# A change to a kernel

A Trainium2 kernel in raw Bass for eight cores. Each change is traced through the code before it is run; then its result is given, and at the end why.

## The inputs

From the reference program:

~~~python
kernel_name = 'mk_flamingo_gated_d2_seqx_r4_2a418d'
~~~

The reference program's inputs, by name, type and shape, before any split over the cores:

~~~text
x: float32 [8, 100, 256]
ctx_768: float32 [8, 361, 192]
mask_BxS2_bk0: bool [8, 361]
g_xattn: float32 [2]
g_ffn: float32 [2]
L0_xattn_Wq: float32 [256, 512]
L0_xattn_Wk: float32 [192, 512]
L0_xattn_Wv: float32 [192, 512]
L0_xattn_Wo: float32 [512, 256]
L0_xattn_bo: float32 [256]
L0_ffn_wf: float32 [256, 256]
L0_ffn_uf: float32 [256, 256]
L0_ffn_bf: float32 [256]
L0_ffn_wi: float32 [256, 256]
L0_ffn_ui: float32 [256, 256]
L0_ffn_bi: float32 [256]
L0_ffn_wc: float32 [256, 256]
L0_ffn_uc: float32 [256, 256]
L0_ffn_bc: float32 [256]
L0_ffn_wo: float32 [256, 256]
L0_ffn_uo: float32 [256, 256]
L0_ffn_bo: float32 [256]
L0_ffn_in_c: float32 [256]
L1_xattn_ln_x_g: float32 [192]
L1_xattn_ln_x_b: float32 [192]
L1_xattn_ln_l_g: float32 [256]
L1_xattn_ln_l_b: float32 [256]
L1_xattn_qn_g: float32 [64]
L1_xattn_kn_g: float32 [64]
L1_xattn_Wq: float32 [256, 256]
L1_xattn_Wkv: float32 [512, 192]
L1_xattn_Wlkv: float32 [512, 256]
L1_xattn_Wo: float32 [256, 256]
L1_xattn_bo: float32 [256]
L1_ffn_router_w: float32 [32, 256]
L1_ffn_router_bias: float32 [32]
L1_ffn_gate_w: float32 [32, 128, 256]
L1_ffn_up_w: float32 [32, 128, 256]
L1_ffn_down_w: float32 [32, 256, 128]
L1_ffn_sgate_w: float32 [512, 256]
L1_ffn_sup_w: float32 [512, 256]
L1_ffn_sdown_w: float32 [256, 512]
~~~

## The kernel

This version passes the check below. Parts that the changes do not touch are left out, as marked.

~~~python
import concourse.bass as bass
from concourse import mybir
from contextlib import ExitStack
NCORES = 8
NB = 8
S = 100
D = 256
KD = D // 128
C = 192
CR = C - 128
L = 361
LE = L + 1
LT = 3
LP = LT * 128
LR = L - 2 * 128
H0 = 8
H1 = 4
DH = 64
I0 = H0 * DH
I1 = H1 * DH
NK1 = LP + S
NE = 32
NSH = 4
GROUP = 4
NGROUPS = (NSH + NE) // GROUP
PART = GROUP * D
EARLY_GROUPS = 2
HALVES = 5
BIG = 1e30
HEADS0 = NB * H0
LNX_G, LNX_B, LNL_G, LNL_B, QN_G, KN_G, IN_C, BF, BI, BC = 0, 2, 4, 6, 8, 9, 10, 12, 14, 16
NCOLS = 18
WF_, WI_, WC_, OVER_CELL, WO_, UO_ = 0, 1, 2, 3, 6, 7
class Jobs:
# ... lines 35 to 40 left out
        for n, (key, kind) in enumerate(seq):
# ... lines 42 to 49 left out
    def bank(self, key):
        return self.banks[self.at[key]]
    def done(self, key):
        return self.at[key] + 1
    def emptied(self, key):
        return self.count[key]
    def before(self, key):
        at = self.at[key]
        same = [n for n in range(at) if self.banks[n] is self.banks[at]]
        return self.left[same[-1]] if same else None
def build(nc, x, consts_in, ctx, ctx_t, mask, rows, w0, wo0, wffn, wlat, wctx, wo1, wrt, wmoe, ident_in, out):
    F = mybir.dt.float32
    R = mybir.dt.float32r
    BF16 = mybir.dt.bfloat16
    ALU = mybir.AluOpType
    ACT = mybir.ActivationFunctionType
    AX = mybir.AxisListType
    with ExitStack() as stack, ExitStack() as early, ExitStack() as late:
        def sb(name, shape, dt=F, where=stack):
            return where.enter_context(nc.sbuf_tensor(name, shape, dt))
        def sem(name):
            return stack.enter_context(nc.semaphore(name))
        ident = sb("ident", [128, 128])
        ROWS = 4 + NE
        consts = sb("consts", [128, ROWS + NCOLS + NB])
        rowb, colv, ownb = consts[:, 0:ROWS], consts[:, ROWS:ROWS + NCOLS], consts[:, ROWS + NCOLS:ROWS + NCOLS + NB]
        gains = sb("gains", [128, 4])
        half_bias = sb("half_bias", [128, 4])
        qk_gain = sb("qk_gain", [128, 1])
        unit = sb("unit", [128, 1])
        nhalf = sb("nhalf", [128, 16])
        twos = sb("twos", [1, S])
        bo_row = sb("bo_row", [1, D])
        onesb = sb("onesb", [1, S], BF16)
        mask8 = sb("mask8", [1, L], mybir.dt.uint8)
        maskb = sb("maskb", [1, NK1], BF16)
        bob = sb("bob", [S, 2, D])
        X = sb("X", [S, NB, D])
        Xo = sb("Xo", [S, D])
        XN0 = sb("XN0", [S, 2, D])
        XN1 = sb("XN1", [S, 2, D])
        bn = sb("bn", [S, 6])
        MV = sb("MV", [S, 4, NB, 2])
        RS = sb("RS", [S, 4, NB])
        P = sb("P", [S, 3, 512])
        PTs = sb("PTs", [128, 2, 4 * S])
        nmax = sb("nmax", [S, HEADS0 + H1])
        esum = sb("esum", [S, HEADS0 + H1])
        spare = sb("spare", [128, 2, I0])
        osb = spare[0:S, :, :]
        inverse, inverse_t = spare[0:S, 0, :], spare[:, 1, 0:4 * S]
        oTh = sb("oTh", [128, 2, 4, S], R)
        oTl = sb("oTl", [128, 2, 4, S], R)
        WF = sb("WF", [128, 8, KD, D])
        xT2 = sb("xT2", [128, 2, KD, S])
        xT2o = sb("xT2o", [128, KD, S])
        cell2 = sb("cell2", [128, 2, KD, S])
        gate_fi = sb("gate_fi", [128, 2 * KD, S])
        gate_c = sb("gate_c", [128, KD, S])
        kept = sb("kept", [128, KD, S])
        entered = sb("entered", [128, KD, S])
        Wlat = sb("Wlat", [128, KD, 3 * I1])
        Wctx = sb("Wctx", [128, 2, 2 * I1])
        Wo1 = sb("Wo1", [128, KD, D])
        Wrt = sb("Wrt", [128, KD, NE])
        kT1 = sb("kT1", [128, KD, NK1])
        V1 = sb("V1", [128, LT + 1, I1])
        scratch = sb("scratch", [128, D])
        bnc = sb("bnc", [128, LT, 6])
        mvc = sb("mvc", [128, LT, 2])
        rstdc = sb("rstdc", [128, LT])
        ssk = sb("ssk", [128, LT * H1])
        rk = sb("rk", [128, LT * H1])
        def chunks(ap, k):
            return ap.rearrange("p (k n) -> p k n", k=k)
        w_raw = [sb(f"w_raw{i}", [128, 3 * PART]) for i in range(EARLY_GROUPS)]
        HALF = KD * I0 // 2
        raw_k, raw_v, raw_q = (w_raw[0][:, i * KD * I0:(i + 1) * KD * I0] for i in range(3))
        def half_of(slot, i):
            return chunks(slot[:, i * HALF:(i + 1) * HALF], KD)
        def in_slot1(lo, n, k):
            return chunks(w_raw[1][:, lo:lo + n], k)
        ctok = in_slot1(0, LT * C, LT)
        cval = in_slot1(LT * C, 2 * LP, 2)
        kraw = in_slot1(LT * C + 2 * LP, LT * I1, LT)
        ksq = in_slot1(LT * C + 2 * LP + LT * I1, LT * I1, LT)
        W0H = sb("W0H", [128, 3, KD, I0], R, early)
        Wq0L = sb("Wq0L", [128, KD, I0], R, early)
# ... lines 138 to 148 left out
        def in_parts(i):
            return [sb(f"{n}{i}", [128, KD, GROUP * 128], R, late) for n in ("wH", "wL")]
# ... lines 151 to 158 left out
        sqs = osb[:, 1, :]
        ssq = sb("ssq", [S, 2 * H1], F, late)
        rq = sb("rq", [S, 2 * H1], F, late)
        qkn = osb[:, 0, :]
        qT1 = sb("qT1", [128, KD, S], F, late)
        P1last = sb("P1last", [S, 512], F, late)
        PT1late = sb("PT1late", [128, 2, 4 * S], F, late)
        P1 = [P[:, h, :] for h in range(H1 - 1)] + [P1last[:, :]]
        PT1 = [PTs[:, h, :] for h in range(2)] + [PT1late[:, h, :] for h in range(2)]
        o1T = sb("o1T", [128, KD, S], F, late)
# ... lines 169 to 178 left out
        late.close()
        bank = [stack.enter_context(nc.psum_tensor(f"bank{i}", [128, 512], F)) for i in range(8)]
        SLOT = [0, 2, 3, 4, 1, 0, 2, 3, 4]
        def part(g, p):
            return w_raw[SLOT[g]][:, p * PART:(p + 1) * PART]
        names = ["ld_x", "ld_xrest", "ld_small", "ld_wv", "ld_wo", "ld_ctok", "ld_l1", "ld_wf", "ld_mask", "stored",
                 "init",
                 "link",
                 "plink",
                 "tanh_g", "whi", "zeroed", "biased", "k_split", "q_split", "wv_split", "wo_split", "ct_high", "ct_split",
                 "st0", "rs0", "xn0", "st1", "rs1", "xn1",
                 "j1", "e1a", "e1v", "h1",
                 "scored", "maxed", "expd", "ptd", "pt_a", "pt_v", "pvd", "recd", "normed", "oth", "otl",
                 "celld", "own_x", "own_t",
                 "cst", "crs", "cnd", "kss", "knd", "mask_set",
                 "hx_done", "thd", "st2", "rs2", "z2d", "ztd", "zt_a", "zt_v", "qkd", "vd", "sqd", "qss", "rqd", "qknd", "qtd", "vcd", "vc_a", "vc_v",
                 "qktd", "qt_a", "kt_a", "v_a", "scored1", "maxed1", "expd1", "ptd1", "pt1_a", "pt1_v", "pvd1", "ot_a", "wod1", "st3", "rs3", "y3d", "ytd", "yt_v", "yt_a",
                 "logd", "lsub", "lexp", "w_done",
                 "w_high", "w_low", "gate_d", "up_d", "sild", "hidd", "htd", "ht_a", "downd", "summed"]
        sems = {n: sem(n) for n in names}
        (ld_x, ld_xrest, ld_small, ld_wv, ld_wo, ld_ctok, ld_l1, ld_wf, ld_mask, stored, init, link, plink,
         tanh_g, whi, zeroed, biased, k_split, q_split, wv_split, wo_split, ct_high, ct_split, st0, rs0, xn0, st1, rs1, xn1, j1, e1a, e1v, h1,
         scored, maxed, expd, ptd, pt_a, pt_v, pvd, recd, normed, oth, otl, celld, own_x, own_t, cst, crs, cnd, kss, knd, mask_set,
         hx_done, thd, st2, rs2, z2d, ztd, zt_a, zt_v, qkd, vd, sqd, qss, rqd, qknd, qtd, vcd, vc_a, vc_v, qktd, qt_a, kt_a, v_a,
         scored1, maxed1, expd1, ptd1, pt1_a, pt1_v, pvd1, ot_a, wod1, st3, rs3, y3d, ytd, yt_v, yt_a,
         logd, lsub, lexp, w_done, w_high, w_low, gate_d, up_d, sild, hidd, htd, ht_a, downd, summed) = (sems[n] for n in names)
        ld_ct = [sem("ld_ct0"), sem("ld_ct1")]
        ld_wk = [sem("ld_wk0"), sem("ld_wk1")]
        ld_wq = [sem("ld_wq0"), sem("ld_wq1")]
        ld_we = [sem(f"ld_we{g}") for g in range(NGROUPS)]
        ld_wd = [sem(f"ld_wd{g}") for g in range(5, NGROUPS)]
        def around0(p, place):
            b, c = divmod(p, H0 // 2)
            n = b + 1
            first = [[("v", b, 2)], [("xt", n), ("wo", b - 1)], [("v", n, 0), ("x1", b - 1)], [("k", n, 1)]]
            if b % 2 == 0:
                second = [[("k", b, 2), ("q", b, 1)], [("k", b, 3), ("gc", b - 2)], [("k", n, 0), ("gf", b - 1)]]
            else:
                second = [[("k", b, 2), ("gc", b - 2)], [("k", b, 3), ("k", n, 0)], [("q", n, 0), ("gf", b - 1)]]
            if b == 0:
                first[1].append(second[1].pop(0))
# ... lines 220 to 230 left out
        FIRST0 = [("k", 0, 1), ("v", 0, 0), ("v", 0, 1)]
        AFTER0 = [("gc", NB - 2), ("kt", 0), ("kt", 1), ("wo", NB - 1), ("kt", 2)] + [(n, NB - 1) for n in ("x1", "gf", "gi", "gc")]
        def left_by(key):
            if key[0] == "v":
                return "dve" if key[2] == LT - 1 else "act"
            if key[0] in ("wo", "ct"):
                return "dve"
            return "act" if key[0] in ("ot", "x1", "gf", "gi", "gc", "kv", "kt") else "both"
        J1 = Jobs([bank[i] for i in (4, 5, 0, 1, 6)], [bank[1], bank[6], bank[0]], [bank[i] for i in (4, 5, 3)],
                  [(key, left_by(key)) for key in BEFORE0 + FIRST0 + [k for p in range(HEADS0 // 2) for i in range(2) for k in around0(p, i)] + AFTER0])
        SBANK = [bank[2], bank[3]]
        AHEAD = len(SBANK)
        SB1 = [bank[2], bank[3], bank[0], bank[1]]
        PB1 = [bank[4], bank[5], bank[6], bank[7]]
        ZT, YT = [bank[5], bank[7]], [bank[1], bank[3]]
        OB1, WB1 = [bank[2], bank[5]], [bank[0], bank[1], bank[3], bank[4]]
        GATE, UP, HT, TOTAL = [bank[4], bank[5]], [bank[6], bank[7]], [bank[0], bank[1]], bank[3]
        block = stack.enter_context(nc.Block())
        @block.sync
        def _(sp):
            def load_ct(b):
                s = b % 2
                if b >= 2:
                    sp.wait_ge(ct_split, b - 1)
                sp.dma_start(cT[:, s, :, :], chunks(ctx_t[b], KD)).then_inc(ld_ct[s], 16)
            def load_half(slot, g, i, done):
                sp.dma_start(slot[:, i * HALF:(i + 1) * HALF], w0[g, i]).then_inc(done[i], 16)
            def load_group(g):
                sp.dma_start(w_raw[SLOT[g]][:, :], wmoe[g, :, :]).then_inc(ld_we[g], 16)
            def load_down(g):
                sp.wait_ge(downd, g - 4)
                sp.dma_start(part(g, 2), wmoe[g, :, 2 * PART:3 * PART]).then_inc(ld_wd[g - 5], 16)
# ... lines 263 to 274 left out
            sp.dma_start(bob[:, 1, :], rows[2 * D:3 * D].partition_broadcast(S)).then_inc(ld_small, 16)
            sp.dma_start(bo_row[:, :], rows[D:2 * D].partition_broadcast(1)).then_inc(ld_small, 16)
            sp.dma_start(X[:, 2:NB, :], chunks(x[:, 2 * D:NB * D], NB - 2)).then_inc(ld_xrest, 16)
            load_ct(2)
# ... lines 279 to 291 left out
            for b in range(3, NB):
                load_ct(b)
            sp.wait_ge(j1, J1.done(("k", NB - 1, H0 // 2 - 1)))
            for g in range(1, 3):
                load_group(g)
            sp.wait_ge(j1, J1.done(("kt", LT - 1)))
            load_group(3)
            sp.wait_ge(vcd, LT)
            load_group(4)
            for g in range(5, NGROUPS):
# ... lines 302 to 311 left out
        def _(pool):
            chain = [0]
            def own_result(ins):
                chain[0] += 1
                ins.then_inc(plink, 1)
                pool.wait_ge(plink, chain[0])
            def power(dst, src, width):
                return pool.tensor_tensor(dst, src, nhalf[0:dst.shape[0], 0:width], ALU.pow)
            pool.memset(nhalf[:, :], -0.5).then_inc(init, 1)
            pool.memset(unit[:, :], 1.0).then_inc(init, 1)
            pool.memset(onesb[:, :], 1.0).then_inc(init, 1)
            pool.memset(twos[:, :], 2.0).then_inc(init, 1)
            def split_ct1():
                pool.wait_ge(ld_ct[1], 16)
                pool.wait_ge(ct_split, 1)
                own_result(pool.tensor_tensor(cTs[0][:, 1, :, :], cT[:, 1, :, :], unit[:, 0:1].unsqueeze(2).broadcast_to([128, 2, LE]), ALU.mult))
                pool.tensor_tensor(cTs[1][:, 1, :, :], cT[:, 1, :, :], cTs[0][:, 1, :, :].bitcast(F), ALU.subtract).then_inc(ct_split, 1)
            pool.wait_ge(init, 4)
            def power0(b):
                pool.wait_ge(st0, b + 1)
                power(RS[:, 0, b:b + 1], MV[:, 0, b, 1:2], 1).then_inc(rs0, 1)
            def power1(b):
                pool.wait_ge(st1, b + 1)
                power(RS[:, 1, b:b + 1], MV[:, 1, b, 1:2], 1).then_inc(rs1, 1)
# ... lines 336 to 350 left out
            def choose_x(b):
                pool.wait_ge(e1v, J1.emptied(("wo", b))[1])
                choose(Xo[:, :], X[:, b, :], b, own_x)
            def choose_t(b):
                pool.wait_ge(e1a, J1.emptied(("x1", b))[1])
                choose(xT2o[:, :, :], xT2[:, b % 2, :, :], b, own_t)
            power0(0)
# ... lines 358 to 374 left out
            for b in range(NB):
                ahead = b % 2 == 0 and b + 2 < NB
                if b:
                    power1(b - 1)
                if ahead and b:
                    power0(b + 2)
                if b == 1:
                    pool.wait_ge(cst, 1)
                    power(rstdc[:, :], mvc[:, :, 1], LT).then_inc(crs, 1)
                if ahead:
                    power0(b + 3)
                if b:
                    choose_x(b - 1)
                    choose_t(b - 1)
                if b == 2:
                    pool.wait_ge(ld_mask, 16)
                    pool.memset(maskb[:, L:LP], -BIG).then_inc(mask_set, 1)
                    pool.memset(maskb[:, LP:NK1], 0.0).then_inc(mask_set, 1)
                    pool.tensor_scalar(maskb[:, 0:L], mask8[:, :], BIG, -BIG, ALU.mult, ALU.add).then_inc(mask_set, 1)
                if b == NB - 1:
                    pool.wait_ge(kss, 1)
                    own_result(power(rk[:, :], ssk[:, :], LT * H1))
                    view = kraw.rearrange("p t (h d) -> p t h d", d=DH)
                    for i in range(LT):
                        pool.tensor_tensor(view[:, i, :, :], view[:, i, :, :],
                                           rk[:, i * H1:(i + 1) * H1].unsqueeze(2).broadcast_to([128, H1, DH]), ALU.mult).then_inc(knd, 1)
            power1(NB - 1)
            choose_x(NB - 1)
            choose_t(NB - 1)
            pool.wait_ge(st2, 1)
            power(RS[:, 2, 0:1], MV[:, 2, 0, 1:2], 1).then_inc(rs2, 1)
            for i in range(2):
                part = slice(i * H1, (i + 1) * H1)
                pool.wait_ge(qss, i + 1)
                power(rq[:, part], ssq[:, part], H1).then_inc(rqd, 1)
            pool.wait_ge(st3, 1)
            power(RS[:, 3, 0:1], MV[:, 3, 0, 1:2], 1).then_inc(rs3, 1)
        @block.tensor
        def _(pe):
            E1 = {"act": e1a, "dve": e1v}
            def empty(key):
                before = J1.before(key)
                if before:
                    pe.wait_ge(E1[before[0]], before[1])
            def emptied(key):
                eng, n = J1.emptied(key)
                pe.wait_ge(E1[eng], n)
            def product(dst, w, v, start, stop):
                pe.matmul(dst, w[0], v[0], start=start, stop=False)
                pe.matmul(dst, w[0], v[1], start=False, stop=False)
                return pe.matmul(dst, w[1], v[0], start=False, stop=stop)
            def pt_wait(g):
                pe.wait_ge(pt_v if g % 2 else pt_a, g // 2 + 1)
            def turn(g):
                pe.wait_ge(expd, g + 1)
                for i in range(LT):
                    m = pe.transpose(bank[4 + g % 2][:, i * S:(i + 1) * S], P[:, g % 3, i * 128:(i + 1) * 128], ident[0:S, 0:S])
                m.then_inc(ptd, 1)
# ... lines 433 to 459 left out
            def turn_rows(dst, src, n):
                for k in range(n):
                    m = pe.transpose(dst[:, k * S:(k + 1) * S], src[:, k * 128:(k + 1) * 128], ident[0:S, 0:S])
                return m
            def gates_of_cell(key):
                name, b = key
                g, dst = {"gf": WF_, "gi": WI_, "gc": WC_}[name], J1.bank(key)
                for i in range(KD):
                    for k in range(KD):
                        pe.matmul(dst[:, i * S:(i + 1) * S], WF[:, OVER_CELL + g, k, i * 128:(i + 1) * 128], cell2[:, b % 2, k, :],
                                  start=i == 0 and k == 0, stop=False)
            def gates_of_x(dst, b, g):
                for i in range(KD):
                    for k in range(KD):
                        m = pe.matmul(dst[:, i * S:(i + 1) * S], WF[:, g, k, i * 128:(i + 1) * 128], xT2[:, b % 2, k, :],
                                      start=False, stop=i == k == KD - 1)
                return m
# ... lines 477 to 486 left out
            def beside(key):
# ... lines 488 to 554 left out
                elif name == "kv":
                    if b == 0:
                        pe.wait_ge(ld_l1, 64)
                    emptied(("ct", b))
                    for k, r in ((0, 128), (1, CR)):
                        m = pe.matmul(dst[:, 0:I1], cval[0:r, k, b * 128:(b + 1) * 128], Wctx[0:r, k, 0:I1], start=k == 0, stop=k == 1)
# ... lines 561 to 565 left out
            def keep_busy(n):
                for i in range(n):
                    pe.matmul(bank[3][0:S, :], P[:, 0, 0:S], P[:, 1, :], start=True, stop=True)
            pe.wait_ge(zeroed, 1)
            keep_busy(5)
# ... lines 571 to 574 left out
            for key in FIRST0:
                beside(key)
            emptied(("k", 0, 0))
            emptied(("xt", 0))
            pe.wait_ge(init, 4)
            for p in range(HEADS0 // 2):
                turn(2 * p)
                turn(2 * p + 1)
                for key in around0(p, 0):
                    beside(key)
                if p + 1 < HEADS0 // 2:
                    score0(p + 1)
                values0(p)
                for key in around0(p, 1):
                    beside(key)
            def keep_warm(n, free):
                for i in range(n):
                    pe.matmul(free[0:S, :], ident[:, 0:S], WF[:, 0, :, :], start=True, stop=True)
            for key in AFTER0:
                if key == ("x1", NB - 1):
                    pt_wait(HEADS0 - 2)
                    pt_wait(HEADS0 - 1)
                    pe.wait_ge(expd, HEADS0)
                    pe.wait_ge(celld, NB)
                    for last in AFTER0[-3:]:
                        gates_of_cell(last)
                beside(key)
            pe.wait_ge(expd, HEADS0)
            hx = bank[2][0:S, 0:D]
            pe.matmul(hx, twos[:, :], bo_row[:, :], start=True, stop=False)
            pe.wait_ge(own_t, NB)
            for k in range(KD):
                pe.matmul(hx, xT2o[:, k, :], WF[:, WO_, k, :], start=False, stop=False)
            def mask_to(h):
                pe.matmul(SB1[h][0:S, 0:NK1], onesb[:, :], maskb[:, :], start=True, stop=False)
            def context_values(i):
                dst = (bank[6], bank[6], bank[7])[i][:, i % 2 * I1:(i % 2 + 1) * I1]
                for k, r in ((0, 128), (1, CR)):
                    m = pe.matmul(dst, cval[0:r, k, i * 128:(i + 1) * 128], Wctx[0:r, k, I1:2 * I1], start=k == 0, stop=k == 1)
                m.then_inc(vcd, 1)
            pe.wait_ge(celld, NB + 1)
            for k in range(KD):
                m = pe.matmul(hx, cell2[:, NB % 2, k, :], WF[:, UO_, k, :], start=False, stop=k == KD - 1)
            m.then_inc(hx_done, 1)
            context_values(0)
            context_values(1)
            pe.wait_ge(mask_set, 3)
            mask_to(2)
            mask_to(3)
            def turn_to(dsts, src):
                for k, dst in enumerate(dsts):
                    m = pe.transpose(dst[:, 0:S], src[:, k * 128:(k + 1) * 128], ident[0:S, 0:S])
                return m
            pe.wait_ge(z2d, 1)
            turn_to(ZT, zN).then_inc(ztd, 1)
            pe.wait_ge(thd, 1)
            mask_to(0)
            mask_to(1)
            pe.wait_ge(zt_v, 1)
            pe.wait_ge(zt_a, 1)
            def of_latents(dst, lo):
                for k in range(KD):
                    m = pe.matmul(dst[0:S, 0:I1], zT[:, k, :], Wlat[:, k, lo:lo + I1], start=k == 0, stop=k == KD - 1)
                return m
            pe.wait_ge(normed, NB)
            pt_wait(HEADS0 - 2)
            pt_wait(HEADS0 - 1)
            pe.wait_ge(vc_a, 1)
            of_latents(bank[4], I1).then_inc(qkd, 1)
            for i in range(KD):
                for k in range(KD):
                    m = pe.matmul(bank[6][:, i * S:(i + 1) * S], Wlat[:, k, i * 128:(i + 1) * 128], zT[:, k, :], start=k == 0, stop=k == KD - 1)
            m.then_inc(qtd, 1)
            of_latents(bank[7], 0).then_inc(qkd, 1)
            def score1(h, lo, n):
                o = DH * (h % 2)
                return pe.matmul(SB1[h][0:S, lo:lo + n], qT1[o:o + DH, h // 2, :], kT1[o:o + DH, h // 2, lo:lo + n], start=False, stop=lo > 0)
            pe.wait_ge(qt_a, 1)
            score1(0, 0, LP)
            score1(1, 0, LP)
            pe.wait_ge(qknd, 1)
            turn_rows(bank[4][:, I1:512], qkn[:, 0:I1], KD).then_inc(qktd, 1)
            score1(2, 0, LP)
            score1(3, 0, LP)
            pe.wait_ge(kt_a, 1)
            for h in range(H1):
                score1(h, LP, S).then_inc(scored1, 1)
            of_latents(bank[5], 2 * I1).then_inc(vd, 1)
            context_values(2)
            for h in range(H1):
                pe.wait_ge(expd1, h + 1)
                if h == 1:
                    pe.wait_ge(v_a, 1)
                if h == 3:
                    pe.wait_ge(vc_v, 1)
                for i in range(4):
                    m = pe.transpose(PB1[h][:, i * S:(i + 1) * S], P1[h][:, i * 128:(i + 1) * 128], ident[0:S, 0:S])
                m.then_inc(ptd1, 1)
            def values1(c, steps):
                for i in steps:
                    k = (128, 128, 128, S)[i]
                    for e in range(2):
                        h = 2 * c + e
                        m = pe.matmul(OB1[c][e * DH:(e + 1) * DH, 0:S], V1[0:k, i, h * DH:(h + 1) * DH], PT1[h][0:k, i * S:(i + 1) * S],
                                      start=i == 0, stop=i == 3)
                        if i == 3:
                            m.then_inc(pvd1, 1)
            def out1(c):
                pe.wait_ge(ot_a, c + 1)
                for h in (2 * c, 2 * c + 1):
                    o = DH * (h % 2)
                    pe.matmul(WB1[h][0:S, 0:D], o1T[o:o + DH, c, :], Wo1[o:o + DH, c, :], start=True, stop=True).then_inc(wod1, 1)
            pe.wait_ge(pt1_v, 1)
            pe.wait_ge(pt1_a, 1)
# ... lines 689 to 698 left out
            def by_experts(dst, g, p, k):
                n = (2 * g + p) % HALVES
                return product(dst[0:S, :], [t[:, k, :] for t in yT], [t[:, k, :] for t in (wH[n], wL[n])], k == 0, k == KD - 1)
            def gate(g):
                pe.wait_ge(w_low, 2 * g + 1)
                if g >= 2:
                    pe.wait_ge(sild, g - 1)
                for k in range(KD):
                    m = by_experts(GATE[g % 2], g, 0, k)
                m.then_inc(gate_d, 1)
            def up(g):
                pe.wait_ge(w_low, 2 * g + 2)
                if g >= 2:
                    pe.wait_ge(hidd, g - 1)
                for k in range(KD):
                    m = by_experts(UP[g % 2], g, 1, k)
                m.then_inc(up_d, 1)
            def turn_hidden(g):
                pe.wait_ge(hidd, g + 1)
                if g >= 2:
                    pe.wait_ge(ht_a, g - 1)
                for i in range(GROUP):
                    m = pe.transpose(HT[g % 2][:, i * S:(i + 1) * S], P[:, g % 2, i * 128:(i + 1) * 128], ident[0:S, 0:S])
                m.then_inc(htd, 1)
            def down(g):
                w = part(g, 2)
                if g >= 5:
                    pe.wait_ge(ld_wd[g - 5], 16)
                pe.wait_ge(ht_a, g + 1)
                for i in range(GROUP):
                    m = pe.matmul(TOTAL[0:S, 0:D], PTs[:, g % 2, i * S:(i + 1) * S], w[:, i * D:(i + 1) * D],
                                  start=g == i == 0, stop=g == NGROUPS - 1 and i == GROUP - 1)
                m.then_inc(downd, 1)
# ... lines 732 to 755 left out
        def _(act):
            def job(key):
                act.wait_ge(j1, J1.done(key))
            def copy(dst, src, scale=1.0):
                return act.activation(dst, src, ACT.Copy, scale=scale)
            def high(dst, src):
                act.activation(dst, src, ACT.Copy).then_inc(whi, 1)
            def high_half(g, slot, i, loaded):
                act.wait_ge(loaded[i], 16)
                high(W0H[:, g, :, i * 256:(i + 1) * 256], half_of(slot, i))
            def high_ct(b):
                s = b % 2
                act.wait_ge(ld_ct[s], 16 * (b // 2 + 1))
                act.wait_ge(j1, J1.done(("k", b - 2, H0 // 2 - 1)))
                copy(cTs[0][:, s, :, :], cT[:, s, :, :]).then_inc(ct_high, 1)
            def exps(g):
                act.wait_ge(maxed, g + 1)
                if g >= 3:
                    act.wait_ge(ptd, g - 2)
                act.activation(P[:, g % 3, 0:L], SBANK[g % AHEAD][0:S, 0:L], ACT.Exp, bias=nmax[:, g:g + 1],
                               accum_out=esum[:, g:g + 1]).then_inc(expd, 1)
            def turned(g):
                act.wait_ge(ptd, g + 1)
                if g >= 2:
                    act.wait_ge(pvd, g - 1)
                copy(PTs[:, g % 2, 0:LT * S], bank[4 + g % 2][:, 0:LT * S]).then_inc(pt_a, 1)
            def out_high(b):
                act.wait_ge(normed, b + 1)
                copy(oTh[:, b % 2, :, :], chunks(oT0[:, :], 4)).then_inc(oth, 1)
            def beside(key):
                name, b = key[0:2]
                s = b % 2
                src = J1.bank(key)
                if left_by(key) == "dve":
                    return
                job(key)
                if name == "xt":
                    copy(xnT0[0][:, :, :], chunks(src[:, 0:4 * S], KD)).then_inc(h1, 1)
                elif name == "x1":
                    if b >= 2:
                        act.wait_ge(own_t, b - 1)
                    copy(xT2[:, s, :, :], chunks(src[:, 0:KD * S], KD), 2.0).then_inc(e1a, 1)
                elif name == "k":
                    if key[2] == 0 and b >= 2:
                        act.wait_ge(scored, H0 * (b - 1))
                    copy(kT0[0][:, s, key[2], :], src[:, 0:LE]).then_inc(h1, 1)
                elif name == "v":
                    if key[2] == 0 and b >= 2:
                        act.wait_ge(pvd, H0 * (b - 1))
                    copy(v0[:, s, key[2], :], src[:, :]).then_inc(e1a, 1)
                elif name == "q":
                    i = key[2] * 2
                    copy(qT0[0][:, b // 2 % 2, i:i + 2, :], chunks(src[:, 0:4 * S], 2), DH ** -0.5).then_inc(h1, 1)
                elif name == "ot":
                    copy(inverse_t[:, :], src[:, 0:4 * S]).then_inc(e1a, 1)
                elif name == "gf":
                    if b == 0:
                        act.wait_ge(biased, 1)
                    for i in range(KD):
                        m = act.activation(gate_fi[:, i, :], src[:, i * S:(i + 1) * S], ACT.Tanh, bias=half_bias[:, i:i + 1], scale=0.25)
                    m.then_inc(e1a, 1)
                elif name == "gi":
                    for i in range(KD):
                        m = act.activation(gate_fi[:, KD + i, :], src[:, i * S:(i + 1) * S], ACT.Tanh, bias=half_bias[:, KD + i:KD + i + 1], scale=0.25)
                    m.then_inc(e1a, 1)
                elif name == "gc":
                    for i in range(KD):
                        m = act.activation(gate_c[:, i, :], src[:, i * S:(i + 1) * S], ACT.Tanh, bias=colv[:, BC + i:BC + i + 1], scale=0.5)
                    m.then_inc(e1a, 1)
                elif name == "kv":
                    copy(kraw[:, b, :], src[:, 0:I1])
                    act.activation(ksq[:, b, :], src[:, 0:I1], ACT.Square).then_inc(e1a, 1)
                elif name == "kt":
                    copy(kT1[:, :, b * 128:(b + 1) * 128], chunks(src[:, 0:D], KD)).then_inc(e1a, 1)
            act.wait_ge(ld_ct[0], 16)
            high(cTs[0][:, 0, :, :], cT[:, 0, :, :])
# ... lines 832 to 846 left out
            def weights_high(n):
                g, p = divmod(n, 2)
                act.wait_ge(ld_we[g], 16)
                if n >= HALVES:
                    before = n - HALVES
                    act.wait_ge(up_d if before % 2 else gate_d, before // 2 + 1)
                copy(wH[n % HALVES][:, :, :], chunks(part(g, p), KD)).then_inc(w_high, 1)
# ... lines 854 to 876 left out
            for key in AFTER0:
                beside(key)
                if key == ("kt", LT - 1):
                    weights_high(3)
                    weights_high(4)
            act.wait_ge(hx_done, 1)
            act.activation(th[:, :], bank[2][0:S, 0:D], ACT.Tanh, scale=0.5).then_inc(thd, 1)
            act.wait_ge(vcd, 2)
            copy(V1[:, 0:2, :], chunks(bank[6][:, :], 2)).then_inc(vc_a, 1)
            act.wait_ge(ztd, 1)
            act.activation(zT[:, 1, :], ZT[1][:, 0:S], ACT.Identity, bias=colv[:, LNL_B + 1:LNL_B + 2],
                           scale=colv[:, LNL_G + 1:LNL_G + 2]).then_inc(zt_a, 1)
            act.wait_ge(qkd, 1)
            act.activation(sqs[:, 0:I1], bank[4][0:S, 0:I1], ACT.Square).then_inc(sqd, 1)
            act.wait_ge(qtd, 1)
            act.activation(qT1[:, :, :], chunks(bank[6][:, 0:KD * S], KD), ACT.Identity, scale=qk_gain[:, 0:1]).then_inc(qt_a, 1)
            act.wait_ge(qkd, 2)
            act.activation(sqs[:, I1:2 * I1], bank[7][0:S, 0:I1], ACT.Square).then_inc(sqd, 1)
            act.wait_ge(qktd, 1)
            copy(kT1[:, :, LP:NK1], chunks(bank[4][:, I1:I1 + KD * S], KD)).then_inc(kt_a, 1)
            def exps1(h):
                g = HEADS0 + h
                act.wait_ge(maxed1, h + 1)
                act.activation(P1[h][:, 0:NK1], SB1[h][0:S, 0:NK1], ACT.Exp, bias=nmax[:, g:g + 1], scale=rq[:, H1 + h:H1 + h + 1],
                               accum_out=esum[:, g:g + 1]).then_inc(expd1, 1)
            exps1(0)
            act.wait_ge(vd, 1)
            copy(V1[0:S, LT, :], bank[5][0:S, 0:I1]).then_inc(v_a, 1)
            for h in range(1, H1):
                exps1(h)
# ... lines 907 to 916 left out
            def gated(g):
                act.wait_ge(gate_d, g + 1)
                if g >= 2:
                    act.wait_ge(hidd, g - 1)
                act.activation(sil[0:S, g % 2, :], GATE[g % 2][0:S, :], ACT.Silu).then_inc(sild, 1)
            def hidden_turned(g):
                act.wait_ge(htd, g + 1)
                if g >= 2:
                    act.wait_ge(downd, g - 1)
                copy(PTs[:, g % 2, :], HT[g % 2][:, 0:GROUP * S]).then_inc(ht_a, 1)
# ... lines 927 to 938 left out
        def _(dve):
            chain = [0]
            def own_result(ins):
                chain[0] += 1
                ins.then_inc(link, 1)
                dve.wait_ge(link, chain[0])
            def job(key):
                dve.wait_ge(j1, J1.done(key))
            def stats(src, p, b, done):
                mv = MV[:, p, b, :]
                own_result(dve.bn_stats(bn[:, :], src))
                own_result(dve.bn_aggr(mv, bn[:, :]))
                if p == 2:
                    dve.tensor_scalar(mv[:, 1:2], mv[:, 1:2], 1.0 + 1e-5, 1e-10, ALU.mult, ALU.add).then_inc(done, 1)
                else:
                    dve.tensor_scalar(mv[:, 1:2], mv[:, 1:2], 1e-5, None, ALU.add).then_inc(done, 1)
            def standardise(dst, src, p, b):
                return dve.tensor_scalar(dst, src, MV[:, p, b, 0:1], RS[:, p, b:b + 1], ALU.subtract, ALU.mult)
            def low(key, dst, src, hi):
                dve.wait_ge(h1, J1.high[key])
                return dve.tensor_tensor(dst, src, hi.bitcast(F), ALU.subtract)
            def low_part(dst, src, hi, n, done):
                dve.wait_ge(whi, n)
                dve.tensor_tensor(dst, src, hi.bitcast(F), ALU.subtract).then_inc(done, 1)
            dve.memset(P[:, :, :], 0.0).then_inc(zeroed, 1)
            def low_half_k(i, n):
                cols = slice(i * 256, (i + 1) * 256)
                src = half_of(raw_k, i)
                dve.wait_ge(whi, n)
                dve.tensor_tensor(Wkv0L[:, 0, cols], src[:, 0, :], W0H[:, 0, 0, cols].bitcast(F), ALU.subtract)
                dve.tensor_tensor(W0H[CR:128, 0, 1, cols], src[CR:128, 1, :], W0H[CR:128, 0, 1, cols].bitcast(F), ALU.subtract).then_inc(k_split, 1)
            def low_half_q(i, n):
                cols = slice(i * 256, (i + 1) * 256)
                low_part(Wq0L[:, :, cols], half_of(raw_q, i), W0H[:, 2, :, cols], n, q_split)
            def low_ct(b):
                s = b % 2
                dve.wait_ge(ct_high, b - 1)
                dve.wait_ge(ct_split, b)
                dve.tensor_tensor(cTs[1][:, s, :, :], cT[:, s, :, :], cTs[0][:, s, :, :].bitcast(F), ALU.subtract).then_inc(ct_split, 1)
            def put_bias(b):
                dve.wait_ge(xn0, b + 1)
                own_result(dve.tensor_tensor(X[:, b, :], X[:, b, :], bob[:, 0, :], ALU.add))
            def standardise_next(n):
                dve.wait_ge(rs0, n + 1)
                standardise(XN0[:, n % 2, :], X[:, n, :], 0, n).then_inc(xn0, 1)
            def maximum(g):
                dve.wait_ge(scored, g + 1)
                dve.tensor_reduce(nmax[:, g:g + 1], SBANK[g % AHEAD][0:S, 0:L], AX.X, ALU.max, negate=True).then_inc(maxed, 1)
            def turned(g):
                dve.wait_ge(ptd, g + 1)
                if g >= 2:
                    dve.wait_ge(pvd, g - 1)
                dve.tensor_copy(PTs[:, g % 2, 0:LT * S], bank[4 + g % 2][:, 0:LT * S]).then_inc(pt_v, 1)
            def sums_inverted(b):
                g0 = b * H0
                dve.wait_ge(expd, g0 + H0)
                own_result(dve.reciprocal(esum[:, g0:g0 + H0], esum[:, g0:g0 + H0]))
                dve.tensor_copy(inverse[:, :].rearrange("p (h d) -> p h d", d=DH),
                                esum[:, g0:g0 + H0].unsqueeze(2).broadcast_to([S, H0, DH])).then_inc(recd, 1)
            def beside(key):
                name, b = key[0:2]
                s = b % 2
                src = J1.bank(key)
                if left_by(key) == "act":
                    return
                if name == "xt":
                    low(key, xnT0[1][:, :, :], chunks(src[:, 0:4 * S], KD), xnT0[0][:, :, :]).then_inc(e1v, 1)
                elif name == "k":
                    c = key[2]
                    low(key, kT0[1][:, s, c, :], src[:, 0:LE], kT0[0][:, s, c, :]).then_inc(e1v, 1)
                elif name == "v":
                    job(key)
                    dve.tensor_copy(v0[0:LR, s, LT - 1, :], src[0:LR, :]).then_inc(e1v, 1)
                elif name == "q":
                    i = key[2] * 2
                    dve.wait_ge(h1, J1.high[key])
                    dve.scalar_tensor_tensor(out=qT0[1][:, b // 2 % 2, i:i + 2, :].rearrange("p k n -> p (k n)"), in0=src[:, 0:4 * S],
                                             scalar=DH ** -0.5, in1=qT0[0][:, b // 2 % 2, i:i + 2, :].bitcast(F).rearrange("p k n -> p (k n)"),
                                             op0=ALU.mult, op1=ALU.subtract).then_inc(e1v, 1)
                elif name == "wo":
                    job(key)
                    dve.scalar_tensor_tensor(out=X[:, b, :], in0=src[0:S, 0:D], scalar=gains[0:S, 0:1], in1=X[:, b, :],
                                             op0=ALU.mult, op1=ALU.add).then_inc(e1v, 1)
                    dve.wait_ge(e1v, J1.emptied(key)[1])
                elif name == "ct":
                    job(key)
                    for k, r in ((0, 128), (1, CR)):
                        m = dve.tensor_scalar(cval[0:r, k, b * 128:(b + 1) * 128], src[0:r, k * 128:(k + 1) * 128],
                                              colv[0:r, LNX_G + k:LNX_G + k + 1], colv[0:r, LNX_B + k:LNX_B + k + 1], ALU.mult, ALU.add)
                    m.then_inc(e1v, 1)
            def normalise(b):
                dve.wait_ge(e1a, J1.emptied(("ot", b))[1])
                dve.wait_ge(pvd, (b + 1) * H0)
                dve.tensor_tensor(oT0[:, :], bank[7][:, 0:4 * S], inverse_t[:, :], ALU.mult).then_inc(normed, 1)
            def out_low(b):
                dve.wait_ge(normed, b + 1)
                dve.wait_ge(oth, b + 1)
                dve.tensor_tensor(oTl[:, b % 2, :, :], chunks(oT0[:, :], 4), oTh[:, b % 2, :, :].bitcast(F), ALU.subtract).then_inc(otl, 1)
            def new_cell(t):
                s = t % 2
                dve.wait_ge(e1a, J1.emptied(("gc", t))[1])
                dve.wait_ge(celld, t + 1)
                dve.scalar_tensor_tensor(out=kept[:, :, :], in0=gate_fi[:, 0:KD, :], scalar=1.0, in1=cell2[:, s, :, :], op0=ALU.add, op1=ALU.mult)
                own_result(dve.scalar_tensor_tensor(out=entered[:, :, :], in0=gate_fi[:, KD:2 * KD, :], scalar=1.0, in1=gate_c[:, :, :],
                                                    op0=ALU.add, op1=ALU.mult))
                dve.scalar_tensor_tensor(out=cell2[:, 1 - s, :, :], in0=kept[:, :, :], scalar=0.5, in1=entered[:, :, :],
                                         op0=ALU.mult, op1=ALU.add).then_inc(celld, 1)
            def x1_norm(b):
                dve.wait_ge(rs1, b + 1)
                standardise(XN1[:, b % 2, :], X[:, b, :], 1, b).then_inc(xn1, 1)
            def weights_low(n):
                g, p = divmod(n, 2)
                dve.wait_ge(w_high, n + 1)
                dve.tensor_tensor(wL[n % HALVES][:, :, :], chunks(part(g, p), KD), wH[n % HALVES][:, :, :].bitcast(F), ALU.subtract).then_inc(w_low, 1)
            dve.wait_ge(ld_x, 32)
            for b in range(2):
                stats(X[:, b, :], 0, b, st0)
            for b in range(2):
                dve.wait_ge(rs0, b + 1)
# ... lines 1058 to 1068 left out
            for key in FIRST0[1:]:
                beside(key)
            for p in range(HEADS0 // 2):
                b, c = divmod(p, H0 // 2)
                ahead = b % 2 == 0 and b + 2 < NB
# ... lines 1074 to 1118 left out
                if c == 2 and b == NB - 1:
                    dve.wait_ge(e1a, J1.emptied(("kv", LT - 1))[1])
                    own_result(dve.tensor_reduce(ssk[:, :], ksq.rearrange("p t (h d) -> p t h d", d=DH), AX.X, ALU.add))
                    dve.tensor_scalar(ssk[:, :], ssk[:, :], 1.0 / DH, 1e-16, ALU.mult, ALU.max).then_inc(kss, 1)
                if ahead and c in ((1, 3) if b == 0 else (1, 2)):
                    n = b + (2 if c == 1 else 3)
# ... lines 1125 to 1140 left out
                    weights_low(c - 1)
            normalise(NB - 1)
            out_low(NB - 1)
            for key in AFTER0:
                if key == ("wo", NB - 1):
                    new_cell(NB - 2)
                if key == ("x1", NB - 1):
                    stats(X[:, NB - 1, :], 1, NB - 1, st1)
                    x1_norm(NB - 1)
                beside(key)
            dve.wait_ge(own_t, NB)
            weights_low(3)
            new_cell(NB - 1)
            weights_low(4)
            dve.wait_ge(own_x, NB)
            dve.wait_ge(thd, 1)
            dve.memset(P1last[:, NK1:512], 0.0)
            own_result(dve.scalar_tensor_tensor(out=Xo[:, :], in0=th[:, :], scalar=gains[0:S, 2:3], in1=Xo[:, :], op0=ALU.mult, op1=ALU.add))
            stats(Xo[:, :], 2, 0, st2)
            dve.wait_ge(rs2, 1)
            standardise(zN[:, :], Xo[:, :], 2, 0).then_inc(z2d, 1)
            dve.wait_ge(z2d, 1)
            own_result(dve.tensor_tensor(Xo[:, :], Xo[:, :], bob[:, 1, :], ALU.add))
            dve.wait_ge(ztd, 1)
            dve.tensor_scalar(zT[:, 0, :], ZT[0][:, 0:S], colv[:, LNL_G:LNL_G + 1], colv[:, LNL_B:LNL_B + 1], ALU.mult, ALU.add).then_inc(zt_v, 1)
            heads = dict(d=DH)
            def square_sums(i):
                part = slice(i * H1, (i + 1) * H1)
                dve.wait_ge(sqd, i + 1)
                own_result(dve.tensor_reduce(ssq[:, part], sqs[:, i * I1:(i + 1) * I1].rearrange("p (h d) -> p h d", **heads), AX.X, ALU.add))
                dve.tensor_scalar(ssq[:, part], ssq[:, part], 1.0 / DH, 1e-16, ALU.mult, ALU.max).then_inc(qss, 1)
            square_sums(0)
            dve.wait_ge(rqd, 1)
            dve.wait_ge(qkd, 1)
            dve.tensor_tensor(qkn[:, 0:I1].rearrange("p (h d) -> p h d", **heads), bank[4][0:S, 0:I1].rearrange("p (h d) -> p h d", **heads),
                              rq[:, 0:H1].unsqueeze(2).broadcast_to([S, H1, DH]), ALU.mult).then_inc(qknd, 1)
            square_sums(1)
            dve.wait_ge(rqd, 2)
            for h in range(H1):
                g = HEADS0 + h
                dve.wait_ge(scored1, h + 1)
                own_result(dve.tensor_reduce(nmax[:, g:g + 1], SB1[h][0:S, 0:NK1], AX.X, ALU.max, negate=True))
                dve.tensor_tensor(nmax[:, g:g + 1], nmax[:, g:g + 1], rq[:, H1 + h:H1 + h + 1], ALU.mult).then_inc(maxed1, 1)
            dve.wait_ge(ptd1, 1)
            dve.tensor_copy(PT1[0], PB1[0][:, 0:4 * S]).then_inc(pt1_v, 1)
            dve.wait_ge(vcd, LT)
            dve.tensor_copy(V1[:, 2, :], bank[7][:, 0:I1]).then_inc(vc_v, 1)
            dve.wait_ge(expd1, H1)
            own_result(dve.reciprocal(esum[:, HEADS0:HEADS0 + H1], esum[:, HEADS0:HEADS0 + H1]))
            own_result(dve.tensor_scalar(esum[:, HEADS0:HEADS0 + H1], esum[:, HEADS0:HEADS0 + H1], gains[0:S, 1:2], None, ALU.mult))
            dve.wait_ge(ptd1, 4)
            dve.tensor_copy(PT1[3], PB1[3][:, 0:4 * S]).then_inc(pt1_v, 1)
            for h in range(H1):
                dve.wait_ge(wod1, h + 1)
                own_result(dve.scalar_tensor_tensor(out=Xo[:, :], in0=WB1[h][0:S, 0:D], scalar=esum[:, HEADS0 + h:HEADS0 + h + 1], in1=Xo[:, :],
                                                    op0=ALU.mult, op1=ALU.add))
            stats(Xo[:, :], 3, 0, st3)
# ... lines 1198 to 1247 left out
def kernel(**inputs):
# ... lines 1249 to 1252 left out
    def pad(v):
        return np.concatenate([v, np.zeros(128 * KD - v.shape[0], v.dtype)]).reshape(KD, 128)
    def twice(w):
        return np.concatenate([w, w[128:]])
    def by_group(w):
        return w.reshape(NGROUPS, GROUP, 128, KD, 128).transpose(0, 4, 3, 1, 2).reshape(NGROUPS, 128, PART)
# ... lines 1259 to 1262 left out
    cols = np.concatenate([pad(a["L1_xattn_ln_x_g"]), pad(a["L1_xattn_ln_x_b"]), pad(a["L1_xattn_ln_l_g"]), pad(a["L1_xattn_ln_l_b"]),
                           np.tile(a["L1_xattn_qn_g"], 2)[None], np.tile(a["L1_xattn_kn_g"], 2)[None], pad(a["L0_ffn_in_c"]),
                           pad(a["L0_ffn_bf"]), pad(a["L0_ffn_bi"]), pad(a["L0_ffn_bc"])])
    def by_partition(w):
        return w.reshape(-1, 128, w.shape[1]).transpose(1, 0, 2).reshape(128, -1)
    def halves(w):
        return np.stack([by_partition(w[:, i * 256:(i + 1) * 256]) for i in range(2)])
    def for_all(v):
        return np.repeat(v[None, :], 128, 0)
# ... lines 1272 to 1295 left out
    aps = {k[3:]: nc.dram_tensor(k, v.shape, mybir.dt.from_np(v.dtype), kind="ExternalInput").ap() for k, v in feeds[0].items()}
    out = nc.dram_tensor("out_0", (S, D), mybir.dt.float32, kind="ExternalOutput").ap()
# ... lines 1298 to 1301 left out
~~~

## The check

Each version is built for the chip and then run in the instruction-level simulator with its race detector on. The run must end, and the outputs must be finite and agree with the reference within bounds. A version can fail by a data race, a semaphore race, a deadlock, NaN or inf, wrong values, a read of memory that it has not written, or a refusal by the build. The simulator fills memory that was never written with NaN and refuses most reads of bytes that still belong to an earlier tile.

## Change 1, to the kernel above

~~~diff
--- before.py
+++ after.py
@@ -82,7 +82,7 @@
         bo_row = sb("bo_row", [1, D])
         onesb = sb("onesb", [1, S], BF16)
         mask8 = sb("mask8", [1, L], mybir.dt.uint8)
-        maskb = sb("maskb", [1, NK1], BF16)
+        maskb = sb("maskb", [1, LP], BF16)
         bob = sb("bob", [S, 2, D])
         X = sb("X", [S, NB, D])
         Xo = sb("Xo", [S, D])
@@ -94,6 +94,7 @@
         P = sb("P", [S, 3, 512])
         PTs = sb("PTs", [128, 2, 4 * S])
         nmax = sb("nmax", [S, HEADS0 + H1])
+        cmax = sb("cmax", [S, 4])
         esum = sb("esum", [S, HEADS0 + H1])
         spare = sb("spare", [128, 2, I0])
         osb = spare[0:S, :, :]
@@ -191,7 +192,7 @@
                  "scored", "maxed", "expd", "ptd", "pt_a", "pt_v", "pvd", "recd", "normed", "oth", "otl",
                  "celld", "own_x", "own_t",
                  "cst", "crs", "cnd", "kss", "knd", "mask_set",
-                 "hx_done", "thd", "st2", "rs2", "z2d", "ztd", "zt_a", "zt_v", "qkd", "vd", "sqd", "qss", "rqd", "qknd", "qtd", "vcd", "vc_a", "vc_v",
+                 "hx_done", "thd", "st2", "rs2", "z2d", "ztd", "zt_a", "zt_v", "qkd", "vd", "scored_c", "sqd", "qss", "rqd", "qknd", "qtd", "vcd", "vc_a", "vc_v",
                  "qktd", "qt_a", "kt_a", "v_a", "scored1", "maxed1", "expd1", "ptd1", "pt1_a", "pt1_v", "pvd1", "ot_a", "wod1", "st3", "rs3", "y3d", "ytd", "yt_v", "yt_a",
                  "logd", "lsub", "lexp", "w_done",
                  "w_high", "w_low", "gate_d", "up_d", "sild", "hidd", "htd", "ht_a", "downd", "summed"]
@@ -199,7 +200,7 @@
         (ld_x, ld_xrest, ld_small, ld_wv, ld_wo, ld_ctok, ld_l1, ld_wf, ld_mask, stored, init, link, plink,
          tanh_g, whi, zeroed, biased, k_split, q_split, wv_split, wo_split, ct_high, ct_split, st0, rs0, xn0, st1, rs1, xn1, j1, e1a, e1v, h1,
          scored, maxed, expd, ptd, pt_a, pt_v, pvd, recd, normed, oth, otl, celld, own_x, own_t, cst, crs, cnd, kss, knd, mask_set,
-         hx_done, thd, st2, rs2, z2d, ztd, zt_a, zt_v, qkd, vd, sqd, qss, rqd, qknd, qtd, vcd, vc_a, vc_v, qktd, qt_a, kt_a, v_a,
+         hx_done, thd, st2, rs2, z2d, ztd, zt_a, zt_v, qkd, vd, scored_c, sqd, qss, rqd, qknd, qtd, vcd, vc_a, vc_v, qktd, qt_a, kt_a, v_a,
          scored1, maxed1, expd1, ptd1, pt1_a, pt1_v, pvd1, ot_a, wod1, st3, rs3, y3d, ytd, yt_v, yt_a,
          logd, lsub, lexp, w_done, w_high, w_low, gate_d, up_d, sild, hidd, htd, ht_a, downd, summed) = (sems[n] for n in names)
         ld_ct = [sem("ld_ct0"), sem("ld_ct1")]
@@ -389,7 +390,6 @@
                 if b == 2:
                     pool.wait_ge(ld_mask, 16)
                     pool.memset(maskb[:, L:LP], -BIG).then_inc(mask_set, 1)
-                    pool.memset(maskb[:, LP:NK1], 0.0).then_inc(mask_set, 1)
                     pool.tensor_scalar(maskb[:, 0:L], mask8[:, :], BIG, -BIG, ALU.mult, ALU.add).then_inc(mask_set, 1)
                 if b == NB - 1:
                     pool.wait_ge(kss, 1)
@@ -590,6 +590,7 @@
             def keep_warm(n, free):
                 for i in range(n):
                     pe.matmul(free[0:S, :], ident[:, 0:S], WF[:, 0, :, :], start=True, stop=True)
+            hx = bank[2][0:S, 0:D]
             for key in AFTER0:
                 if key == ("x1", NB - 1):
                     pt_wait(HEADS0 - 2)
@@ -599,14 +600,13 @@
                     for last in AFTER0[-3:]:
                         gates_of_cell(last)
                 beside(key)
-            pe.wait_ge(expd, HEADS0)
-            hx = bank[2][0:S, 0:D]
-            pe.matmul(hx, twos[:, :], bo_row[:, :], start=True, stop=False)
+                if key == ("x1", NB - 1):
+                    pe.matmul(hx, twos[:, :], bo_row[:, :], start=True, stop=False)
             pe.wait_ge(own_t, NB)
             for k in range(KD):
                 pe.matmul(hx, xT2o[:, k, :], WF[:, WO_, k, :], start=False, stop=False)
             def mask_to(h):
-                pe.matmul(SB1[h][0:S, 0:NK1], onesb[:, :], maskb[:, :], start=True, stop=False)
+                pe.matmul(SB1[h][0:S, 0:LP], onesb[:, :], maskb[:, :], start=True, stop=False)
             def context_values(i):
                 dst = (bank[6], bank[6], bank[7])[i][:, i % 2 * I1:(i % 2 + 1) * I1]
                 for k, r in ((0, 128), (1, CR)):
@@ -618,7 +618,7 @@
             m.then_inc(hx_done, 1)
             context_values(0)
             context_values(1)
-            pe.wait_ge(mask_set, 3)
+            pe.wait_ge(mask_set, 2)
             mask_to(2)
             mask_to(3)
             def turn_to(dsts, src):
@@ -648,10 +648,10 @@
             of_latents(bank[7], 0).then_inc(qkd, 1)
             def score1(h, lo, n):
                 o = DH * (h % 2)
-                return pe.matmul(SB1[h][0:S, lo:lo + n], qT1[o:o + DH, h // 2, :], kT1[o:o + DH, h // 2, lo:lo + n], start=False, stop=lo > 0)
+                return pe.matmul(SB1[h][0:S, lo:lo + n], qT1[o:o + DH, h // 2, :], kT1[o:o + DH, h // 2, lo:lo + n], start=lo > 0, stop=True)
             pe.wait_ge(qt_a, 1)
-            score1(0, 0, LP)
-            score1(1, 0, LP)
+            score1(0, 0, LP).then_inc(scored_c, 1)
+            score1(1, 0, LP).then_inc(scored_c, 1)
             pe.wait_ge(qknd, 1)
             turn_rows(bank[4][:, I1:512], qkn[:, 0:I1], KD).then_inc(qktd, 1)
             score1(2, 0, LP)
@@ -1036,9 +1036,10 @@
                 dve.tensor_tensor(oTl[:, b % 2, :, :], chunks(oT0[:, :], 4), oTh[:, b % 2, :, :].bitcast(F), ALU.subtract).then_inc(otl, 1)
             def new_cell(t):
                 s = t % 2
-                dve.wait_ge(e1a, J1.emptied(("gc", t))[1])
+                dve.wait_ge(e1a, J1.emptied(("gf", t))[1])
                 dve.wait_ge(celld, t + 1)
                 dve.scalar_tensor_tensor(out=kept[:, :, :], in0=gate_fi[:, 0:KD, :], scalar=1.0, in1=cell2[:, s, :, :], op0=ALU.add, op1=ALU.mult)
+                dve.wait_ge(e1a, J1.emptied(("gc", t))[1])
                 own_result(dve.scalar_tensor_tensor(out=entered[:, :, :], in0=gate_fi[:, KD:2 * KD, :], scalar=1.0, in1=gate_c[:, :, :],
                                                     op0=ALU.add, op1=ALU.mult))
                 dve.scalar_tensor_tensor(out=cell2[:, 1 - s, :, :], in0=kept[:, :, :], scalar=0.5, in1=entered[:, :, :],
@@ -1153,8 +1154,8 @@
             new_cell(NB - 1)
             weights_low(4)
             dve.wait_ge(own_x, NB)
+            dve.memset(P1last[:, NK1:512], 0.0)
             dve.wait_ge(thd, 1)
-            dve.memset(P1last[:, NK1:512], 0.0)
             own_result(dve.scalar_tensor_tensor(out=Xo[:, :], in0=th[:, :], scalar=gains[0:S, 2:3], in1=Xo[:, :], op0=ALU.mult, op1=ALU.add))
             stats(Xo[:, :], 2, 0, st2)
             dve.wait_ge(rs2, 1)
@@ -1175,8 +1176,18 @@
             dve.tensor_tensor(qkn[:, 0:I1].rearrange("p (h d) -> p h d", **heads), bank[4][0:S, 0:I1].rearrange("p (h d) -> p h d", **heads),
                               rq[:, 0:H1].unsqueeze(2).broadcast_to([S, H1, DH]), ALU.mult).then_inc(qknd, 1)
             square_sums(1)
+            for h in range(2):
+                dve.wait_ge(scored_c, h + 1)
+                m = dve.tensor_reduce(cmax[:, 2 * h:2 * h + 1], SB1[h][0:S, 0:LP], AX.X, ALU.max, negate=True)
+            own_result(m)
             dve.wait_ge(rqd, 2)
-            for h in range(H1):
+            for h in range(2):
+                g = HEADS0 + h
+                dve.wait_ge(scored1, h + 1)
+                own_result(dve.tensor_reduce(cmax[:, 2 * h + 1:2 * h + 2], SB1[h][0:S, LP:NK1], AX.X, ALU.max, negate=True))
+                dve.tensor_scalar(nmax[:, g:g + 1], cmax[:, 2 * h:2 * h + 1], cmax[:, 2 * h + 1:2 * h + 2], rq[:, H1 + h:H1 + h + 1],
+                                  ALU.min, ALU.mult).then_inc(maxed1, 1)
+            for h in range(2, H1):
                 g = HEADS0 + h
                 dve.wait_ge(scored1, h + 1)
                 own_result(dve.tensor_reduce(nmax[:, g:g + 1], SB1[h][0:S, 0:NK1], AX.X, ALU.max, negate=True))
~~~

### Trace

**Step 1. The diff in order.**
- `maskb` shrinks from `[1, NK1]` (484) to `[1, LP]` (384), BF16.
- New SBUF tensor `cmax [S, 4]`, fp32.
- New semaphore `scored_c`, in both the name list and the unpacking.
- Pool: the memset of `maskb[:, LP:NK1]` and its `mask_set` increment go.
- PE: the `hx` bias matmul (bank 2) moves into the `AFTER0` loop after `("x1", 7)`; a second `expd` wait goes.
- PE: `mask_to` covers 0:384; the `mask_set` wait becomes 2.
- PE: `score1` uses `start=lo > 0, stop=True`; heads 0 and 1 increment `scored_c` on their context part.
- DVE: `new_cell` starts `kept` after `gf`, and waits for `gc` before `entered`.
- DVE: the `P1last` memset moves above the `thd` wait.
- DVE: heads 0 and 1 reduce columns 0:384 early, then 384:484, and combine them with `min` and `mult`.

**Step 2. Mask and semaphore counts.** Two Pool instructions now increment `mask_set`: the memset of 361:384 and the `tensor_scalar` of 0:361. Together they write all 384 elements, and `pe.wait_ge(mask_set, 2)` needs both. The matmul shapes agree at 384 columns. `names` and the tuple insert `scored_c` at the same place, after `vd`, so no later name shifts.

**Step 3. Does `start=True` on the second part destroy the first?** For head 0, `mask_to(0)` writes bank 2 columns 0:384 with start, setting those bits. `score1(0, 0, 384)` has start False and adds to the mask. `score1(0, 384, 100)` has start True; the Trainium skill's PSUM page says this clears the written bits of the whole 2 KiB bank over the touched quadrants, but not the data. No later matmul accumulates onto 0:384 in that group, so the finished sums remain and columns 384:484 are overwritten. The values are right for all four heads.

**Step 4. The moved bias matmul.** It runs after the `x1` branch, which contains `pe.wait_ge(expd, HEADS0)`, so all 64 exponentials have read banks 2 and 3. The later jobs `gf`, `gi`, `gc` take banks from J1's lists, which name 0, 1, 3, 4, 5 and 6, not 2. The group in bank 2 stays undisturbed until `hx_done`. `twos` is covered by `init` 4. The wait that covers the load of `bo_row` is among left-out lines, so it is not judged.

**Step 5. `new_cell`.** `kept` reads only `gate_fi[:, 0:KD, :]`, the forget half, which the `gf` job writes with its `e1a` increment. Its other input is `cell2[:, s]`, guarded by `celld >= t + 1`. `entered` reads the input half and `gate_c`, after the `gc` wait. In the printed tail the order is `gf`, `gi`, `gc`, so the `gc` count covers `gi`. The write to `cell2[:, 1 - s]` still follows `gc`. This closes.

**Step 6. The `P1last` memset.** `P1last` is in the late region, which can share bytes with early tensors. Before it, DVE has passed `new_cell(7)`, hence the `e1a` count of `gc` 7, the last J1 job on PE, and `own_x` 8. PE's earlier layer-0 reads precede that job. The remaining `hx` work reads `xT2o`, `cell2` and `WF`, which are not early tensors. Moving past `thd` removes no needed order.

**Step 7. The arithmetic of the split maximum.** `cmax[:, 2h]` and `cmax[:, 2h+1]` hold negated maxima; their `min` is the negated maximum of the union. `mult` by `rq` then gives the former `nmax`. Both pointer scalars are fp32 `[100, 1]`, and `rqd >= 2` precedes use. `own_result(m)` waits for the second early reduction, the first being earlier on the same FIFO; each late reduction has its own wait. No `cmax` column is read unwritten.

**Step 8. Who else touches bank 2 and bank 3 during the early reductions?** DVE executes
`dve.wait_ge(scored_c, h + 1)` and reads `SB1[h][0:S, 0:LP]`: bank 2 for h = 0, bank 3 for h = 1. PE, after `scored_c` reaches 2, runs: wait `qknd`, transposes into bank 4, `score1(2, ...)` in bank 0, `score1(3, ...)` in bank 1, wait `kt_a >= 1`, then `score1(0, LP, S)` into bank 2 and `score1(1, LP, S)` into bank 3. These write columns 384:484 of the banks that DVE reads.

Question: does some wait put DVE's reads before those writes? `qknd` is incremented by DVE before `square_sums(1)`, hence before both reductions. `kt_a` comes from ACT, after `act.wait_ge(qktd, 1)`, and `qktd` comes from PE. ACT's preceding steps wait on `qkd`, `qtd` and `ztd`, all PE signals. The one Pool link, `rqd` 2, is consumed by DVE. Nothing incremented after the early reductions is awaited by PE before the latent scores; `maxed1` comes later still and needs `scored1`. The edge is missing.

**Step 9. Are disjoint columns a defence?** No: the PSUM page says any two engines on one bank and quadrant collide even at disjoint columns. Both accesses cover partitions 0 to 99. The start matmul also clears written bits over that whole bank.

**Step 10. Can they overlap in time?** From `qknd`, PE does two transposes and two 384-column fp32 matmuls while ACT makes its bank 4 copy. From the same point DVE does a 256-element reduction, a small scalar operation with waits, then two 384-element PSUM reductions of about 0.5 µs each. The second reduction, in bank 3, can well be running when PE reaches the latent parts. Before the change, the reduction waited on `scored1`, incremented by the bank's last score write, so this pair did not exist.

**Step 11. Remaining places.** The late reductions wait for `scored1 >= h + 1`, after that bank's last score matmul. Heads 2 and 3 keep the old order. No wait cycle appears: `scored_c` depends on `qt_a` and the mask, not on the new reductions.

**Step 12. Weighing.** The counts, the bit behaviour, the moved memset and the maximum all close. The unordered pair of step 8 stays open: DVE reading banks 2 and 3 against PE's writes in the same banks. The forecast is a PSUM bank conflict reported as a data race; the doubt left is whether the detector pairs disjoint columns by bank when its timing happens to keep them apart.

Verdict before the run: it fails with a data race (chance of passing: 20 in 100).

### Result

The version failed with a data race.

~~~text
PsumBankConflict: PSUM bank conflict (core 0): PE WRITE(bank2) and the earlier DVE READ(bank2) both use PSUM bank 2, partitions 0-31, and nothing orders them: the earlier instruction is DVE instruction #339 and engine PE is only synchronized with DVE instructions through #336.
Prior Instruction I-3820 : DVE TensorReduce wait:S[scored_c]>=1 out=[dt.float32@cmax_set:[[4, 100], [1, 1]]] in=[dt.float32@bank2_set:[[512, 100], [1, 384]]] op=AluOpType.max axis=AxisListType.X negate=True 
Current Instruction I-2048 :  PE Matmult wait:S[kt_a]>=1 out=[dt.float32@bank2_set+384:[[512, 100], [1, 100]]] in=[dt.float32@kT1_set+384:[[968, 64], [1, 100]], dt.float32@qT1_set:[[200, 64], [1, 100]]] start_tensor_calc=True stop_tensor_calc=True tile_size=(64, 128) tile_position=(0, 0)  update:S[scored1]++1
~~~

## Trying a fix

Step 8 found this: DVE #339 is the early `tensor_reduce` of head 0 behind `scored_c`, the PE write is `score1(0, LP, S)` behind `kt_a`, and PE knows DVE only through #336. Head 1 repeats it in bank 3. PE must wait for each early reduction before that bank's latent part.

~~~diff
--- before.py
+++ after.py
@@ -193,5 +193,5 @@
                  "celld", "own_x", "own_t",
                  "cst", "crs", "cnd", "kss", "knd", "mask_set",
-                 "hx_done", "thd", "st2", "rs2", "z2d", "ztd", "zt_a", "zt_v", "qkd", "vd", "scored_c", "sqd", "qss", "rqd", "qknd", "qtd", "vcd", "vc_a", "vc_v",
+                 "hx_done", "thd", "st2", "rs2", "z2d", "ztd", "zt_a", "zt_v", "qkd", "vd", "scored_c", "maxed_c", "sqd", "qss", "rqd", "qknd", "qtd", "vcd", "vc_a", "vc_v",
                  "qktd", "qt_a", "kt_a", "v_a", "scored1", "maxed1", "expd1", "ptd1", "pt1_a", "pt1_v", "pvd1", "ot_a", "wod1", "st3", "rs3", "y3d", "ytd", "yt_v", "yt_a",
                  "logd", "lsub", "lexp", "w_done",
@@ -201,5 +201,5 @@
          tanh_g, whi, zeroed, biased, k_split, q_split, wv_split, wo_split, ct_high, ct_split, st0, rs0, xn0, st1, rs1, xn1, j1, e1a, e1v, h1,
          scored, maxed, expd, ptd, pt_a, pt_v, pvd, recd, normed, oth, otl, celld, own_x, own_t, cst, crs, cnd, kss, knd, mask_set,
-         hx_done, thd, st2, rs2, z2d, ztd, zt_a, zt_v, qkd, vd, scored_c, sqd, qss, rqd, qknd, qtd, vcd, vc_a, vc_v, qktd, qt_a, kt_a, v_a,
+         hx_done, thd, st2, rs2, z2d, ztd, zt_a, zt_v, qkd, vd, scored_c, maxed_c, sqd, qss, rqd, qknd, qtd, vcd, vc_a, vc_v, qktd, qt_a, kt_a, v_a,
          scored1, maxed1, expd1, ptd1, pt1_a, pt1_v, pvd1, ot_a, wod1, st3, rs3, y3d, ytd, yt_v, yt_a,
          logd, lsub, lexp, w_done, w_high, w_low, gate_d, up_d, sild, hidd, htd, ht_a, downd, summed) = (sems[n] for n in names)
@@ -659,4 +659,6 @@
             pe.wait_ge(kt_a, 1)
             for h in range(H1):
+                if h < 2:
+                    pe.wait_ge(maxed_c, h + 1)
                 score1(h, LP, S).then_inc(scored1, 1)
             of_latents(bank[5], 2 * I1).then_inc(vd, 1)
@@ -1179,6 +1181,6 @@
             for h in range(2):
                 dve.wait_ge(scored_c, h + 1)
-                m = dve.tensor_reduce(cmax[:, 2 * h:2 * h + 1], SB1[h][0:S, 0:LP], AX.X, ALU.max, negate=True)
-            own_result(m)
+                dve.tensor_reduce(cmax[:, 2 * h:2 * h + 1], SB1[h][0:S, 0:LP], AX.X, ALU.max, negate=True).then_inc(maxed_c, 1)
+            dve.wait_ge(maxed_c, 2)
             dve.wait_ge(rqd, 2)
             for h in range(2):
~~~

Each early reduction now increments `maxed_c`, and PE waits for 1 before bank 2 and for 2 before bank 3. DVE's own wait for 2 replaces `own_result(m)`. No cycle appears, because the reductions need only `scored_c` and signals that PE, ACT and Pool give before the latent parts. One more semaphore is needed. The doubt is a fault hidden behind the first, such as one resting on left-out lines, which seems less likely than a pass. Chance of passing: 89 in 100.

The patched version passed the check.

The run confirms that the two waits are enough for the check; the patched version was not run on a chip. The patch cures the fault, since PE now waits for counts that the two reductions themselves increment. It gives up any overlap of those reductions with the latent parts of their banks, and heads 2 and 3 queue behind the same waits. A single wait for `maxed_c` 2 before the loop would also order both banks, with less overlap.

## Why change 1 failed

The deciding rule is from the Trainium skill's PSUM page: two engines may not use one bank and quadrant at once, even in disjoint columns. Before the change the first reduction of each bank waited for `scored1`, which that bank's last score matmul increments, so no score write could follow an unfinished read.

A chip would be exposed too: where the two accesses overlap, the page gives error 1004 and mostly wrong reads. Not run.

The trace in hindsight. The forecast was right. Step 8 decided it and holds. Step 9's rule is confirmed by the message, which pairs a read of columns 0 to 383 with a write from 384, settling step 12's doubt about disjoint columns. Step 10's overlap in time was an estimate that picked bank 3; the message names bank 2 and rests on missing order. The pass of the patched version also bears out the steps that closed the mask, the written bits and the split maximum. Step 4 left the `bo_row` load wait unjudged, and step 6's sharing of early bytes leans on left-out lines; the check reported nothing at either place.

To carry over. When a reduction of a PSUM bank is moved ahead of a matmul that writes the same bank and quadrants, check that the matmul's engine waits, directly or through other engines, for a count that is given only once the reduction has finished, even if the columns are disjoint.
